# A change to a kernel

A Trainium2 kernel in raw Bass. Each change is traced through the code before it is run; then its result is given, and at the end why.

## The inputs

From the reference program:

~~~python
kernel_name = 'mk_vit_tower_d1_tok_img768_r4_859951'
~~~

The reference program's inputs, by name, type and shape:

~~~text
x: float32 [16, 3, 112, 112]
L0_tok_conv_w: float32 [192, 3, 16, 16]
L0_tok_conv_b: float32 [192]
L0_tok_pos_table: float32 [1024, 192]
L0_attn_W_Q: float32 [12, 192, 64]
L0_attn_b_Q: float32 [12, 64]
L0_attn_W_K: float32 [12, 192, 64]
L0_attn_b_K: float32 [12, 64]
L0_attn_W_V: float32 [12, 192, 64]
L0_attn_b_V: float32 [12, 64]
L0_attn_W_O: float32 [12, 64, 192]
L0_attn_b_O: float32 [192]
L0_ffn_gate_w: float32 [8, 192]
L0_ffn_w13: float32 [8, 1024, 192]
L0_ffn_w2: float32 [8, 192, 512]
L0_ffn_norm_w: float32 [8, 192]
~~~

## The kernel

This version passes the check below. Parts that the changes do not touch are left out, as marked.

~~~python
from contextlib import ExitStack
import numpy as np
import concourse.bass as bass
from concourse import mybir
IMAGES, CHANNELS, SIDE, PATCH = 16, 3, 112, 16
PER_SIDE = SIDE // PATCH
TOK = PER_SIDE * PER_SIDE
D = 192
DA, DR = 128, 64
HEADS, DH = 12, 64
QKV = HEADS * DH
HP = HEADS // 2
EXPERTS, TOPK, HID = 8, 2, 512
N = IMAGES * TOK
CAP = -(-5 * TOPK * N // (4 * EXPERTS))
GRID = 32
PT = 2 * TOK
PAIRS = IMAGES // 2
PH = 4
SLOT = 64
EVEN = TOK + 1
KC = CHANNELS * PATCH * PATCH // 128
STRIDE = 256
EROWS = (CAP + 1) // 2
EC = 2 * EROWS
JT = HID // 128
XW = D + 4
LAID = 112
ONCHIP = ((EXPERTS - 2, 1), (EXPERTS - 1, 0), (EXPERTS - 1, 1))
PARTS = 2
QUARTERS = 4
FAR = float(1 << 20)
# ... lines 33 to 39 stand in the diff
    parts = nc.dram_tensor("parts", [TOPK * N + EXPERTS * STRIDE, D], f32, kind="Internal").ap()
    with ExitStack() as ctx:
        def sb(name, shape, dt=f32):
            return ctx.enter_context(nc.sbuf_tensor(name, shape, dt))
        def sem(name):
            return ctx.enter_context(nc.semaphore(name))
# ... lines 46 to 63 stand in the diff
        filler = sb("filler", [128, 512], bf16)
        xp = sb("xp", [128, PH, KC, PT])
        h = sb("h", [PT, PAIRS, D])
# ... lines 67 to 69 left out
        qT = sb("qT", [128, HP, PH, 2, SLOT])
        kT = sb("kT", [128, HP, PH, 2, TOK])
        v = sb("v", [128, PH, QKV])
        stats = sb("stats", [PT, 2, 6])
        mv = sb("mv", [PT, 2, 2])
        ve = sb("ve", [PT, 2])
# ... lines 76 to 86 stand in the diff
        stats2 = sb("stats2", [PT, 2, 6])
        mv2 = sb("mv2", [PT, 2, 2])
        ve2 = sb("ve2", [PT, 2, 2])
        scale2 = sb("scale2", [PT, PH, 2])
        shift2 = sb("shift2", [PT, PH, 2])
        bscale = sb("bscale", [PT, PH, 2])
        row = sb("row", [PT, 2, TOPK, XW])
        top = sb("top", [PT, 2, 8])
        topi = sb("topi", [PT, 2, 8], u32)
        oneh = sb("oneh", [PT, 2, TOPK, EXPERTS])
        both = sb("both", [PT, 2, EXPERTS], bf16)
        seen = sb("seen", [PT, EXPERTS], bf16)
        gap = sb("gap", [PT, 2])
        ratio = sb("ratio", [PT, 2])
        picked = sb("picked", [PT, TOPK, EXPERTS])
        place = sb("place", [PT, TOPK])
        far = sb("far", [PT, TOPK])
        first = sb("first", [PT, 2, TOPK])
        slotf = sb("slotf", [PT, TOPK])
        slot = sb("slot", [PT, PH, TOPK], u32)
        wsum = sb("wsum", [PT, 1])
        share = sb("share", [PT, 2, TOPK])
        csum = sb("csum", [PT, 1])
        base = sb("base", [PT, PAIRS, D])
# ... lines 111 to 117 stand in the diff
        zeA = sb("zeA", [128, 2, 2, EC], f32r)
        zeR = sb("zeR", [128, 2, EC], f32r)
        tokens_row = sb("tokens_row", [EROWS, N])
# ... lines 121 to 126 left out
        hT = vflat[:, 0:2 * JT * EC].rearrange("p (j t n) -> p j t n", j=2, t=JT)
        sg = vflat[:, 2 * JT * EC:2 * JT * EC + 4 * EC].rearrange("p (k n) -> p k n", k=4)
        qflat = qT[:].rearrange("p a b c d -> p (a b c d)")
# ... lines 130 to 136 stand in the diff
        ld_w = [sem(f"ld_w{j}") for j in range(2)]
        ld_d = [sem(f"ld_d{j}") for j in range(2)]
        ld_e = [sem(f"ld_e{j}") for j in range(2)]
        y_zeroed, all_zeroed, filler_ready = (sem(x) for x in ("y_zeroed", "all_zeroed", "filler_ready"))
        conv_done, yt_done, v_done, qk_done = (sem(x) for x in ("conv_done", "yt_done", "v_done", "qk_done"))
        s_done, pt_done, z_done, wo_done = (sem(x) for x in ("s_done", "pt_done", "z_done", "wo_done"))
        h2t_done, lg_done, before_done = (sem(x) for x in ("h2t_done", "lg_done", "before_done"))
# ... lines 144 to 151 stand in the diff
        both_ready, gap_ready, ratio_ready = (sem(x) for x in ("both_ready", "gap_ready", "ratio_ready"))
        before_read, slot_ready, seen_ready, base_ready = (sem(x) for x in ("before_read", "slot_ready", "seen_ready", "base_ready"))
        scattered = [[sem(f"scattered{a}{k}") for k in range(TOPK)] for a in range(2)]
        dve_seq, pool_seq = sem("dve_seq"), sem("pool_seq")
        et_done, gu_done, down_done = sem("et_done"), sem("gu_done"), sem("down_done")
        zehi_ready, zelo_ready, sg_ready, hT_ready = (sem(x) for x in ("zehi_ready", "zelo_ready", "sg_ready", "hT_ready"))
        ehi_ready, elo_ready, toke_ready, ye_ready = (sem(x) for x in ("ehi_ready", "elo_ready", "toke_ready", "ye_ready"))
        sent = [[sem(f"sent{j}{r}") for r in range(2)] for j in range(2)]
        ld_numbers = sem("ld_numbers")
        ld_part = [[sem(f"ld_part{k}{b}") for b in range(PARTS)] for k in range(TOPK)]
        member_ready, yohi_ready, yolo_ready, combined = (sem(x) for x in ("member_ready", "yohi_ready", "yolo_ready", "combined"))
        out_ready, stored = sem("out_ready"), sem("stored")
        CA = KC // 2
        FIRST, LAST = range(PH), range(PH, PAIRS)
        block = ctx.enter_context(nc.Block())
        def conv_bank(p):
# ... lines 168 to 174 stand in the diff
            return (s + PH + 2,) if -2 <= s < 2 else ()
        def quarter(t, b):
            n = PAIRS // QUARTERS
            return t[b * n * PT:(b + 1) * n * PT, :].rearrange("(p q) d -> q p d", q=PT)
        def quarter_of(t, b):
            n = PAIRS // QUARTERS
# ... lines 181 to 190 left out
        def _(sp):
# ... lines 192 to 195 left out
            def load_slots(e, j):
                sp.dma_start(xe[:, j], slots[bass.ds(e * STRIDE, STRIDE), :].rearrange("(p two) d -> p two d", two=2)).then_inc(ld_e[j], 16)
            sp.dma_start(convw[:, 0:CA], conv_w[:, 0:CA]).then_inc(ld_conv[0], 16)
            sp.dma_start(xp[:, 0], patches[0]).then_inc(ld_x[0], 16)
            sp.dma_start(convw[:, CA:KC], conv_w[:, CA:KC]).then_inc(ld_conv[1], 16)
            for p in FIRST[1:]:
                sp.dma_start(xp[:, p], patches[p]).then_inc(ld_x[p], 16)
            for w in range(3):
                sp.dma_start(raw[:, w * 2 * QKV:(w + 1) * 2 * QKV], w_qkv[w]).then_inc(ld_qkv[w], 16)
# ... lines 205 to 218 stand in the diff
            for j in range(2):
                load_w2(j, j)
            sp.dma_start(tokens_row[:], numbers).then_inc(ld_numbers, 16)
            for a in range(2):
                for k in range(TOPK):
                    sp.wait_ge(scattered[a][k], 16 * PAIRS // 2)
# ... lines 225 to 247 left out
        def _(pe):
            mm = nc.tensor.matmul
            def conv(p):
# ... lines 251 to 255 left out
                for c in range(KC):
                    if p == 0 and c % CA == 0:
                        pe.wait_ge(ld_conv[c // CA], 16)
                    last = mm(ps[0:PT, conv_bank(p), 0:D], xp[:, p % PH, c, :], convw[:, c, :], start=(c == 0), stop=(c == KC - 1))
# ... lines 260 to 272 left out
            def values(p):
# ... lines 274 to 278 left out
                for j in range(2):
# ... lines 280 to 285 left out
                    last = mm(o, yR[:, q, :], wqkv[:, 2, 1, 1, c], start=False, stop=True)
                last.then_inc(v_done, 1)
            def queries_keys(half):
                pe.wait_ge(ylo_ready, PH * (half + 1))
                for n in range(2 * HP):
                    w, hp = n // HP, n % HP
# ... lines 292 to 304 left out
                    mm(o, wqkv[:, w, 0, 0, c], tokens(yA[:, 0]), start=True, stop=False)
                    mm(o, wqkv[:, w, 0, 0, c], tokens(yA[:, 1]), start=False, stop=False)
                    mm(o, wqkv[:, w, 1, 0, c], tokens(yA[:, 0]), start=False, stop=False)
                    mm(o, wqkv[:, w, 0, 1, c], tokens(yR[:]), start=False, stop=False)
                    mm(o, wqkv[:, w, 1, 1, c], tokens(yR[:]), start=False, stop=True).then_inc(qk_done, 1)
            def scores(p):
# ... lines 311 to 316 stand in the diff
                        pe.wait_ge(k_ready, HP * (p // PH) + max(hp + 1, 3))
                    for i in range(2):
# ... lines 319 to 325 stand in the diff
                pe.wait_ge(v_ready, p + 1)
                for hp in range(HP):
                    last = nc.tensor.transpose(ps[:, 2 + hp // 3, (hp % 3) * 128:(hp % 3 + 1) * 128],
                                               prob[:, p % 2, 2 * hp:2 * hp + 2].rearrange("p a t -> p (a t)"), ident[:])
                last.then_inc(pt_done, 1)
            def outputs(p):
                pe.wait_ge(pt_ready, p + 1)
                if p >= 1:
                    pe.wait_ge(z_ready, p)
                for hp in range(HP):
                    for i in range(2):
                        r = slice(SLOT * i, SLOT * (i + 1))
                        for a in range(2):
                            hd = 2 * hp + a
                            last = mm(ps[DH * a:DH * (a + 1), 4 + i, hp * TOK:(hp + 1) * TOK], v[r, p % PH, DH * hd:DH * (hd + 1)], probT[r, hp, a, :],
                                      start=True, stop=True)
                last.then_inc(z_done, 1)
            def project(p):
                pe.wait_ge(z_ready, p + 1)
# ... lines 345 to 356 stand in the diff
                for c in range(2):
                    last = nc.tensor.transpose(ps[0:D // 2, 6, 256 + c * PT:256 + (c + 1) * PT], h2[:, p % PH, c * D // 2:(c + 1) * D // 2], ident[0:PT, 0:PT])
                last.then_inc(h2t_done, 1)
            def logits(p):
                pe.wait_ge(h2T_ready, p + 1)
                if p >= 1:
                    pe.wait_ge(before_read, p)
                else:
                    pe.wait_ge(ylo_ready, PH + 2)
                for c in range(2):
                    last = mm(ps[0:PT, 7, 256:256 + EXPERTS], h2T[:, c, :], gatec[:, c, :], start=(c == 0), stop=(c == 1))
# ... lines 368 to 374 left out
            def bias_values():
# ... lines 376 to 380 left out
                for c in range(2):
                    last = mm(ps[0:D // 2, 7, 256:256 + EXPERTS], mean[:], gatew[:, c, :], start=(c == 0), stop=(c == 1))
                last.then_inc(bo_done, 1)
            def keep_busy(n, bank):
                for _ in range(n):
                    mm(ps[:, bank, :], filler[:, 0:128], filler[:], start=True, stop=True)
            pe.wait_ge(filler_ready, 1)
            keep_busy(8, 0)
            for p in FIRST:
                conv(p)
                if p == PH - 2:
                    pe.wait_ge(ld_columns, 16)
# ... lines 393 to 395 left out
            keep_busy(8, conv_bank(0))
            transpose_y(PH - 1)
            keep_busy(6, conv_bank(0))
# ... lines 399 to 404 stand in the diff
                if in_pairs(s + 2) and s != PH - 2:
                    scores(s + 2)
                if s in (0, 1, 2):
# ... lines 408 to 410 left out
                if in_pairs(s - 1):
                    project(s - 1)
                if in_pairs(s - 2):
# ... lines 414 to 418 left out
                if s == PH - 2:
                    transpose_y(PAIRS - 1)
                if in_pairs(s):
                    outputs(s)
                if in_pairs(s - 1):
                    transpose_h2(s - 1)
                if in_pairs(s - 2):
                    count_before(s - 2)
# ... lines 427 to 433 stand in the diff
            def transpose_x(e, j):
                for r in range(2):
                    c = r * EROWS
                    nc.tensor.transpose(ps[:, j, c:c + EROWS], xe[0:EROWS, j, r, 0:DA], ident[0:EROWS, 0:EROWS])
                    last = nc.tensor.transpose(ps[0:DR, j, EC + c:EC + c + EROWS], xe[0:EROWS, j, r, DA:D], ident[0:EROWS, 0:EROWS])
                last.then_inc(et_done, 1)
            def gate_up(e):
# ... lines 441 to 443 left out
                for jt in range(JT):
                    if e >= 1:
                        pe.wait_ge(hT_ready, JT * (e - 1) + jt + 1)
                    for u in range(2):
# ... lines 448 to 455 left out
                        last = mm(o, wsp[:, j, 1, 1, w], zeR[:, j, :], start=False, stop=True)
                    last.then_inc(gu_done, 1)
            def down(e):
# ... lines 459 to 461 left out
                for r in range(2):
# ... lines 463 to 466 left out
                    for jt in range(JT):
                        last = mm(ps[0:EROWS, 6 + r, 0:D], hT[:, j, jt, r * EROWS:(r + 1) * EROWS], w2s[:, j, jt, :],
# ... lines 469 to 474 left out
            def combine(i):
# ... lines 476 to 480 left out
                for p in range(PAIRS):
                    o = ps[0:PT, p // 2, (p % 2) * D:(p % 2 + 1) * D]
                    mm(o, member[:, i, p * PT:(p + 1) * PT], yo[:, i, 0, :], start=(i == 0 and p % 2 == 0), stop=False)
                    last = mm(o, member[:, i, p * PT:(p + 1) * PT], yo[:, i, 1, :], start=False, stop=(i == len(ONCHIP) - 1 and p % 2 == 1))
# ... lines 485 to 499 left out
        @block.scalar
        def _(act):
            A = nc.scalar.activation
# ... lines 503 to 508 stand in the diff
                A(yA[:, 0, q, :].rearrange("q (i s) -> q i s", i=2)[:, :, 0:TOK], ps[:, bank, 0:PT].rearrange("q (i t) -> q i t", i=2), ACT.Copy)
                A(yR[0:DR, q, :].rearrange("q (i s) -> q i s", i=2)[:, :, 0:TOK], ps[0:DR, bank, 128:128 + PT].rearrange("q (i t) -> q i t", i=2),
                  ACT.Copy).then_inc(yhi_ready, 1)
            def queries_keys(half, some):
                for n in some:
                    w, hp = n // HP, n % HP
                    act.wait_ge(qk_done, 2 * HP * half + n + 1)
# ... lines 516 to 522 left out
            def diagonal(p):
# ... lines 524 to 526 left out
                A(probT[:].rearrange("k (b h) a t -> k b (h a) t", b=2), ps[:, 2:4, 0:384].rearrange("k b (h q) -> k b h q", q=SLOT)[:, :, :, 0:TOK],
                  ACT.Copy).then_inc(pt_ready, 1)
            def weigh_second(p):
                act.wait_ge(gap_ready, p + 1)
                if p >= 2:
                    act.wait_ge(bscale_ready, p - 1)
# ... lines 533 to 542 stand in the diff
            def outputs(p):
# ... lines 544 to 550 stand in the diff
                    act.wait_ge(ld_rowwise, 16)
                if p >= 2:
                    for k in range(TOPK):
                        act.wait_ge(scattered[p % 2][k], 16 * (p // 2))
                A(row[:, p % 2, :, 0:D], h2[:, p % PH, None, :].to_broadcast([PT, TOPK, D]), ACT.Identity, scale=scale2[:, p % PH, 1:2],
                  bias=shift2[:, p % PH, 1:2])
                A(row[:, p % 2, :, D + 1:D + 3], tno[:, p], ACT.Copy).then_inc(row_ready, 1)
# ... lines 558 to 562 left out
            def bases_of(p):
                act.wait_ge(bscale_ready, p + 1)
                A(base[:, p, :], h2[:, p % PH, :], ACT.Identity, scale=bscale[:, p % PH, 0:1], bias=bscale[:, p % PH, 1:2]).then_inc(base_ready, 1)
            def split_hi(e, c):
                j = e % 2
                if c == 0:
                    act.wait_ge(ld_w[j], 16 * (e // 2 + 1))
                A(wsp[:, j, 0, c, :], raw13[j][:, c * W13:(c + 1) * W13], ACT.Copy).then_inc(ehi_ready, 1)
# ... lines 571 to 578 left out
            act.wait_ge(ld_columns, 16)
            act.wait_ge(all_zeroed, 1)
            queries_keys(0, range(HP))
            A(bvx[:], bv[:, :, None].to_broadcast([128, HP, PT]), ACT.Copy).then_inc(bvx_ready, 1)
            for s in STEPS:
                if in_pairs(s):
# ... lines 585 to 612 stand in the diff
            def x_hi(e):
                j = e % 2
                act.wait_ge(et_done, e + 1)
                A(zeA[:, j, 0, :], ps[:, j, 0:EC], ACT.Copy, scale=raw13[j][:, 2 * W13:2 * W13 + 1])
                A(zeR[0:DR, j, :], ps[0:DR, j, EC:2 * EC], ACT.Copy, scale=raw13[j][0:DR, 2 * W13 + 1:2 * W13 + 2]).then_inc(zehi_ready, 1)
            def silu(e, jt):
# ... lines 619 to 621 left out
                A(sg[:, jt, :], ps[:, 2 + jt, 0:EC], ACT.Silu).then_inc(sg_ready, 1)
            def weigh(e):
                j = e % 2
                act.wait_ge(toke_ready, e + 1)
                for r in range(2):
                    act.wait_ge(down_done, 2 * e + r + 1)
                    if (e, r) in ONCHIP:
                        A(yo[:, ONCHIP.index((e, r)), 0, :], ps[0:EROWS, 6 + r, 0:D], ACT.Copy, scale=cwe[:, e, r:r + 1]).then_inc(yohi_ready, 1)
                        continue
# ... lines 631 to 637 stand in the diff
                silu(0, jt)
            for e in range(EXPERTS - 2):
                for jt in range(JT):
                    silu(e + 1, jt)
                    if jt < 2:
                        split_hi(e + 2, jt)
# ... lines 644 to 653 left out
        def _(pool):
            P = nc.gpsimd
# ... lines 656 to 677 left out
            def scales2(p):
# ... lines 679 to 681 left out
                P.tensor_scalar(ve2[:, a, 0:1], mv2[:, a, 1:2], 1.0, LN_EPS, ALU.mult, ALU.add).then_inc(pool_seq, 1)
                P.tensor_scalar(ve2[:, a, 1:2], mv2[:, a, 1:2], RMS_GAIN, RMS_BIAS, ALU.mult, ALU.add).then_inc(pool_seq, 1)
                P.tensor_scalar(shift2[:, q, 0:1], mv2[:, a, 0:1], -1.0, 0.0, ALU.mult, ALU.add).then_inc(pool_seq, 1)
                pool.wait_ge(pool_seq, n + 3)
                P.tensor_tensor(scale2[:, q, :], ve2[:, a, :], mhalf[:], ALU.pow).then_inc(pool_seq, 1)
                n += 4
                pool.wait_ge(pool_seq, n)
                P.tensor_tensor(shift2[:, q, 1:2], shift2[:, q, 0:1], scale2[:, q, 1:2], ALU.mult).then_inc(scale2_ready, 1)
            def biased(p):
# ... lines 691 to 699 stand in the diff
                if p == 0:
                    pool.wait_ge(zeroed, 16 * (EXPERTS + 1))
                for k in range(TOPK):
                    P.indirect_dma_start(slots, bass.IndirectOffsetOnAxis(slot[:, p % PH, k:k + 1], 0), row[:, p % 2, k, :], None,
                                         bounds_check=EXPERTS * STRIDE - 1, oob_is_err=False).then_inc(scattered[p % 2][k], 16)
            for p in FIRST:
                norm(p)
            for s in STEPS:
                for p in embedded(s - 1):
# ... lines 709 to 724 stand in the diff
                        continue
                    pool.wait_ge(toke_ready, e + 1)
                    pool.wait_ge(ye_ready, 2 * e + r + 1)
                    P.indirect_dma_start(parts, bass.IndirectOffsetOnAxis(toke[:, e, r:r + 1], 0), ye[0:EROWS, e % 2, r, :], None,
                                         bounds_check=TOPK * N + EXPERTS * STRIDE - 1, oob_is_err=True).then_inc(sent[e % 2][r], 16)
        @block.vector
        def _(dve):
            V = nc.vector
            n = 0
            def mark(ins):
                nonlocal n
                n += 1
                ins.then_inc(dve_seq, 1)
                return n
            def then(ins):
                dve.wait_ge(dve_seq, mark(ins))
# ... lines 741 to 751 left out
            def y_lo(p):
# ... lines 753 to 756 left out
                V.tensor_tensor(two(yA[:, 1, q, :])[:, :, 0:TOK], two(ps[:, bank, 0:PT]), two(yA[:, 0, q, :].bitcast(f32))[:, :, 0:TOK], ALU.subtract)
                V.tensor_tensor(two(yR[DR:128, q, :])[:, :, 0:TOK], two(ps[0:DR, bank, 128:128 + PT]), two(yR[0:DR, q, :].bitcast(f32))[:, :, 0:TOK],
                                ALU.subtract).then_inc(ylo_ready, 1)
            def keys(half, some):
                for hp in some:
                    m = HP + hp
                    dve.wait_ge(qk_done, 2 * HP * half + m + 1)
                    o = ps[:, (0, 1, 4, 5)[m % 4], 0:2 * PH * EVEN].rearrange("q (s t) -> q s t", t=EVEN)
# ... lines 765 to 789 stand in the diff
                if in_pairs(p):
                    dve.wait_ge(wo_done, p + 1)
# ... lines 792 to 794 left out
                    V.tensor_tensor(h2[:, p % PH, :], ps[0:PT, 6, 0:D], h[:, p, :], ALU.add).then_inc(h2_ready, 1)
                if in_pairs(r):
                    dve.wait_ge(lg_done, r + 1)
                    largest = mark(V.max(top[:, a, :], lg))
                if in_pairs(p):
                    dve.wait_ge(h2_ready, p + 1)
                    if p >= 2:
                        dve.wait_ge(scale2_ready, p - 1)
                    moments = mark(V.bn_stats(stats2[:, p % 2, :], h2[:, p % PH, :]))
                if in_pairs(r):
# ... lines 805 to 811 stand in the diff
                    V.bn_aggr(mv2[:, p % 2, :], stats2[:, p % 2, :]).then_inc(mv2_ready, 1)
                if in_pairs(r):
                    dve.wait_ge(index_ready, r + 1)
                    if r >= 2:
                        dve.wait_ge(seen_ready, r - 1)
                    onehot = mark(V.tensor_tensor(oneh[:, a], eno[:], topi[:, a, 0:TOPK, None].to_broadcast([PT, TOPK, EXPERTS]), ALU.is_equal))
# ... lines 818 to 863 stand in the diff
                last = V.tensor_tensor(wsp[:, j, 1, half, :], raw13[j][:, half * W13:(half + 1) * W13], wsp[:, j, 0, half, :].bitcast(f32), ALU.subtract)
                if half:
                    last.then_inc(elo_ready, 1)
            def split_qkv(w, c):
                dve.wait_ge(whi_ready, w + 1)
                last = V.tensor_tensor(wqkv[:, w, 1, c, :], raw[:, (2 * w + c) * QKV:(2 * w + c + 1) * QKV], wqkv[:, w, 0, c, :].bitcast(f32), ALU.subtract)
                if c:
                    last.then_inc(wlo_ready, 1)
            dve.wait_ge(ld_rowwise, 16)
# ... lines 873 to 888 left out
                    split_qkv(w, c)
            dve.wait_ge(ld_columns, 16)
# ... lines 891 to 922 stand in the diff
                V.tensor_copy(cwe[:, e, :], xe[0:EROWS, j, :, D])
                V.tensor_copy(toke[:, e, :], xe[0:EROWS, j, :, D + 1]).then_inc(toke_ready, 1)
                dve.wait_ge(zehi_ready, e + 1)
                V.scalar_tensor_tensor(zeA[:, j, 1, :], ps[:, j, 0:EC], raw13[j][:, 2 * W13:2 * W13 + 1], zeA[:, j, 0, :].bitcast(f32), ALU.mult, ALU.subtract)
                V.scalar_tensor_tensor(zeR[DR:128, j, :], ps[0:DR, j, EC:2 * EC], raw13[j][0:DR, 2 * W13 + 1:2 * W13 + 2], zeR[0:DR, j, :].bitcast(f32),
                                       ALU.mult, ALU.subtract).then_inc(zelo_ready, 1)
            def gated(e, jt):
                dve.wait_ge(sg_ready, JT * e + jt + 1)
                V.tensor_tensor(hT[:, e % 2, jt, :], sg[:, jt, :], ps[:, 2 + jt, EC:2 * EC], ALU.mult).then_inc(hT_ready, 1)
# ... lines 932 to 971 left out
def kernel(x, L0_tok_conv_w, L0_tok_conv_b, L0_tok_pos_table, L0_attn_W_Q, L0_attn_b_Q, L0_attn_W_K, L0_attn_b_K,
# ... lines 973 to 975 left out
    A = np.asarray
# ... lines 977 to 985 left out
    def qkv(w):
        return parts(A(w).transpose(1, 0, 2).reshape(D, QKV))
    def head_bias(b):
        return A(b).reshape(HP, 128).T
    w13 = [np.concatenate([parts(A(L0_ffn_w13)[e].T), parts(A(L0_ffn_norm_w)[e][:, None])], axis=1) for e in range(EXPERTS)]
    blank = np.zeros((EXPERTS * STRIDE, XW), np.float32)
    blank[:, D + 1] = TOPK * N + np.arange(EXPERTS * STRIDE)
    blank[:, D + 2] = -1.0
# ... lines 994 to 1000 stand in the diff
    arrays = {
        "patches": px,
        "conv_w": A(L0_tok_conv_w).reshape(D, KC, 128).transpose(2, 1, 0),
        "w_qkv": np.stack([qkv(L0_attn_W_Q), qkv(L0_attn_W_K), qkv(L0_attn_W_V)]),
# ... lines 1005 to 1014 stand in the diff
    }
    nc = bacc.Bacc("TRN2", target_bir_lowering=False, num_devices=1)
    feed, args = {}, []
    for name, a in arrays.items():
        feed[name] = np.ascontiguousarray(a)
        args.append(nc.dram_tensor(name, feed[name].shape, mybir.dt.from_np(feed[name].dtype), kind="ExternalInput").ap())
    out = nc.dram_tensor("out", (N, D), mybir.dt.float32, kind="ExternalOutput").ap()
    vit_block(nc, *args, out)
    got = run_bass_kernel_spmd(nc, [feed], core_ids=[0])
    return got.results[0]["out"].reshape(IMAGES, TOK, D)
~~~

## The check

Each version is built for the chip and then run in the instruction-level simulator with its race detector on. The run must end, and the outputs must be finite and agree with the reference within bounds. A version can fail by a data race, a semaphore race, a deadlock, NaN or inf, wrong values, a read of memory that it has not written, or a refusal by the build. The simulator fills memory that was never written with NaN and refuses most reads of bytes that still belong to an earlier tile.

## Change 1, to the kernel above

~~~diff
--- before.py
+++ after.py
@@ -33,7 +33,7 @@
 LN_EPS, RMS_EPS = 1e-5, 1e-6
 RMS_GAIN, RMS_BIAS = 1.0 + RMS_EPS / 4, LN_EPS * RMS_EPS / 4
 IGNORE = -100000.0
-def vit_block(nc, patches, conv_w, w_qkv, w_o, w13, w2, by_column, by_row, before, blank, zeros, numbers, out):
+def vit_block(nc, patches, conv_w, w_qkv, w_o, w13, w2, by_column, by_row, before, masking, blank, zeros, numbers, out):
     f32, f32r, bf16, u32 = mybir.dt.float32, mybir.dt.float32r, mybir.dt.bfloat16, mybir.dt.uint32
     ALU, ACT, AX = mybir.AluOpType, mybir.ActivationFunctionType, mybir.AxisListType
     slots = nc.dram_tensor("slots", [EXPERTS * STRIDE, XW], f32, kind="Internal").ap()
@@ -46,18 +46,19 @@
         convw = sb("convw", [128, KC, D])
         raw = sb("raw", [128, 3 * 2 * QKV])
         wqkv = sb("wqkv", [128, 3, 2, 2, QKV], f32r)
-        wos = sb("wos", [128, 2, HP, D], f32r)
-        columns = sb("columns", [128, 128 + 3 * HP + 2 * EXPERTS + TOK])
+        wo = sb("wo", [128, HP, D])
+        columns = sb("columns", [128, 128 + 3 * HP + 2 * EXPERTS])
         ident = columns[:, 0:128]
         bq, bk, bv = (columns[:, 128 + w * HP:128 + (w + 1) * HP] for w in range(3))
         gatew = columns[0:D // 2, 128 + 3 * HP:128 + 3 * HP + 2 * EXPERTS].rearrange("q (c e) -> q c e", c=2)
-        mask = columns[:, 128 + 3 * HP + 2 * EXPERTS:]
         rowwise = sb("rowwise", [PT, 3 * D + TOPK * EXPERTS + 2 * TOPK * PAIRS])
         posb, convb, bo = (rowwise[:, w * D:(w + 1) * D] for w in range(3))
         eno = rowwise[:, 3 * D:3 * D + TOPK * EXPERTS].rearrange("q (k e) -> q k e", k=TOPK)
         tno = rowwise[:, 3 * D + TOPK * EXPERTS:].rearrange("q (p k c) -> q p k c", k=TOPK, c=2)
         earlier = sb("earlier", [PT, PT], bf16)
         ones = sb("ones", [PT, PT], bf16)
+        masks = sb("masks", [128, 128 + 3 * PT], bf16)
+        identb, causal = masks[:, 0:128], masks[:, 128:128 + 3 * PT]
         mhalf = sb("mhalf", [PT, 2])
         mean = sb("mean", [D // 2, D // 2])
         gatec = sb("gatec", [D // 2, 2, EXPERTS])
@@ -76,11 +77,11 @@
         rstd = sb("rstd", [PT, 2])
         sm = sb("sm", [128, 2, HEADS, TOK])
         prob = sb("prob", [128, 2, HEADS, SLOT])
-        smax = sb("smax", [128, 2, HEADS])
+        smax = sb("smax", [128, HEADS])
         ssum = sb("ssum", [128, 2, HEADS])
         srec = sb("srec", [128, 2, HEADS])
         probT = sb("probT", [128, HP, 2, TOK])
-        zs = sb("zs", [128, 2, 2, HP, PT], f32r)
+        zs = sb("zs", [128, 2, HP, PT])
         bvx = sb("bvx", [128, HP, PT])
         h2 = sb("h2", [PT, PH, D])
         h2T = sb("h2T", [D // 2, 2, PT])
@@ -111,7 +112,6 @@
         W13 = 2 * HID
         RAW = 2 * W13 + 2
         raw13 = [raw[:, j * RAW:(j + 1) * RAW] for j in range(2)]
-        wo = raw[:, 0:HP * D].rearrange("q (c d) -> q c d", c=HP)
         wsp = wqkv[:].rearrange("q w s c n -> q (w s c n)")[:, 0:8 * W13].rearrange("q (j s c n) -> q j s c n", j=2, s=2, c=2)
         cwe = sb("cwe", [EROWS, EXPERTS, 2])
         toke = sb("toke", [EROWS, EXPERTS, 2], u32)
@@ -130,7 +130,7 @@
         ye = qflat[:, 0:4 * D].rearrange("p (j r d) -> p j r d", j=2, r=2)
         part = sb("part", [PT, TOPK, PAIRS, D])
         ps = ctx.enter_context(nc.psum_tensor("ps", [128, 8, 512], f32))
-        ld_columns, ld_rowwise, ld_before, ld_wo, zeroed = (sem(x) for x in ("ld_columns", "ld_rowwise", "ld_before", "ld_wo", "zeroed"))
+        ld_columns, ld_rowwise, ld_before, ld_masks, ld_wo, zeroed = (sem(x) for x in ("ld_columns", "ld_rowwise", "ld_before", "ld_masks", "ld_wo", "zeroed"))
         ld_conv = [sem(f"ld_conv{j}") for j in range(2)]
         ld_x = [sem(f"ld_x{p}") for p in range(PH)]
         ld_qkv = [sem(f"ld_qkv{w}") for w in range(3)]
@@ -144,8 +144,8 @@
         h_ready, mv_ready, rstd_ready, y_ready, hb_ready = (sem(x) for x in ("h_ready", "mv_ready", "rstd_ready", "y_ready", "hb_ready"))
         yhi_ready, ylo_ready, v_ready, q_ready = (sem(x) for x in ("yhi_ready", "ylo_ready", "v_ready", "q_ready"))
         k_ready, whi_ready, wlo_ready = (sem(x) for x in ("k_ready", "whi_ready", "wlo_ready"))
-        sm_ready, smax_ready, sx_ready, exp_ready, p_ready = (sem(x) for x in ("sm_ready", "smax_ready", "sx_ready", "exp_ready", "p_ready"))
-        pt_ready, zhi_ready, z_ready, wohi_ready, wo_ready = (sem(x) for x in ("pt_ready", "zhi_ready", "z_ready", "wohi_ready", "wo_ready"))
+        sm_ready, exp_ready, p_ready = (sem(x) for x in ("sm_ready", "exp_ready", "p_ready"))
+        pt_ready, z_ready = (sem(x) for x in ("pt_ready", "z_ready"))
         h2_ready, mv2_ready, scale2_ready, index_ready = (sem(x) for x in ("h2_ready", "mv2_ready", "scale2_ready", "index_ready"))
         h2T_ready, row_ready, bscale_ready = (sem(x) for x in ("h2T_ready", "row_ready", "bscale_ready"))
         bvx_ready, bo_done, bo_ready = (sem(x) for x in ("bvx_ready", "bo_done", "bo_ready"))
@@ -168,7 +168,7 @@
             return PH + p if p < PH else 6
         def yt_bank(p):
             return p if p < PH else 7 if p < PAIRS - 2 else p % 2
-        STEPS = range(-2, PAIRS + 2)
+        STEPS = range(-2, PAIRS + 3)
         def in_pairs(p):
             return 0 <= p < PAIRS
         def embedded(s):
@@ -205,14 +205,11 @@
             for p in FIRST:
                 sp.wait_ge(conv_done, p + 1)
                 sp.dma_start(xp[:, p], patches[PH + p]).then_inc(ld_x[p], 16)
-            sp.wait_ge(wlo_ready, 1)
-            sp.dma_start(wo, w_o).then_inc(ld_wo, 16)
+            sp.dma_start(wo[:], w_o).then_inc(ld_wo, 16)
             for e in range(EXPERTS):
                 sp.dma_start(slots[e * STRIDE:(e + 1) * STRIDE, :], blank[e * STRIDE:(e + 1) * STRIDE, :]).then_inc(zeroed, 16)
             sp.dma_start(parts[0:TOPK * N, :].rearrange("(q n) d -> q (n d)", q=LAID), zeros).then_inc(zeroed, 16)
             sp.wait_ge(wlo_ready, 3)
-            sp.wait_ge(wo_ready, 1)
-            sp.wait_ge(bo_done, 1)
             for j in range(2):
                 load_w13(j, j)
             sp.wait_ge(conv_done, PAIRS)
@@ -311,6 +308,8 @@
                 if p >= 1:
                     pe.wait_ge(sm_ready, p)
                 for hp in range(HP):
+                    if hp % 3 == 0:
+                        mm(ps[:, hp // 3, 0:3 * PT], identb, causal, start=True, stop=False)
                     if p % PH == 0:
                         if hp == 0:
                             pe.wait_ge(q_ready, HP * (p // PH + 1))
@@ -319,7 +318,7 @@
                         c = (hp % 3) * PT + i * TOK
                         for a in range(2):
                             r = slice(DH * a, DH * (a + 1))
-                            last = mm(ps[r, hp // 3, c:c + TOK], qT[r, hp, p % PH, i, :], kT[r, hp, p % PH, i, :], start=True, stop=True)
+                            last = mm(ps[r, hp // 3, c:c + TOK], qT[r, hp, p % PH, i, :], kT[r, hp, p % PH, i, :], start=False, stop=(hp % 3 == 2 and i == 1))
                 last.then_inc(s_done, 1)
             def transpose_p(p):
                 pe.wait_ge(p_ready, p + 1)
@@ -345,12 +344,8 @@
                 if p >= 1:
                     pe.wait_ge(h2T_ready, p)
                 pe.wait_ge(h_ready, PAIRS - 1 if p == 0 else PAIRS)
-                if p == 0:
-                    pe.wait_ge(wo_ready, 1)
                 for c in range(HP):
-                    mm(ps[0:PT, 6, 0:D], zs[:, p % 2, 0, c, :], wos[:, 0, c, :], start=(c == 0), stop=False)
-                    mm(ps[0:PT, 6, 0:D], zs[:, p % 2, 0, c, :], wos[:, 1, c, :], start=False, stop=False)
-                    last = mm(ps[0:PT, 6, 0:D], zs[:, p % 2, 1, c, :], wos[:, 0, c, :], start=False, stop=(c == HP - 1))
+                    last = mm(ps[0:PT, 6, 0:D], zs[:, p % 2, c, :], wo[:, c, :], start=(c == 0), stop=(c == HP - 1))
                 last.then_inc(wo_done, 1)
             def transpose_h2(p):
                 pe.wait_ge(h2_ready, p + 1)
@@ -399,6 +394,7 @@
             pe.wait_ge(all_zeroed, 1)
             queries_keys(0)
             pe.wait_ge(ld_before, 16)
+            pe.wait_ge(ld_masks, 16)
             for s in STEPS:
                 if in_pairs(s):
                     transpose_p(s)
@@ -427,7 +423,7 @@
                 for p in embedded(s):
                     conv(p)
                 if s >= PAIRS - 1:
-                    keep_busy((6, 4, 22)[s - PAIRS + 1], 3)
+                    keep_busy((6, 6, 6, 18)[s - PAIRS + 1], 3)
                 if s == PH - 2:
                     queries_keys(1)
                     scores(s + 2)
@@ -503,6 +499,7 @@
             act.dma_start(columns[:], by_column).then_inc(ld_columns, 16)
             act.dma_start(rowwise[:], by_row).then_inc(ld_rowwise, 16)
             act.dma_start(earlier[:], before).then_inc(ld_before, 16)
+            act.dma_start(masks[:], masking).then_inc(ld_masks, 16)
             def y_hi(p):
                 act.wait_ge(yt_done, p + 1)
                 q, bank = p % PH, yt_bank(p)
@@ -533,10 +530,10 @@
                 act.wait_ge(scale2_ready, p + 1)
                 A(ratio[:, p % 2:p % 2 + 1], gap[:, p % 2:p % 2 + 1], ACT.Exp, scale=scale2[:, p % PH, 0:1]).then_inc(ratio_ready, 1)
             def exponentials(p):
-                act.wait_ge(sx_ready, p + 1)
+                act.wait_ge(sm_ready, p + 1)
                 if p >= 2:
                     act.wait_ge(pt_done, p - 1)
-                A(prob[:, p % 2, :, 0:TOK], sm[:, p % 2], ACT.Exp).then_inc(exp_ready, 1)
+                A(prob[:, p % 2, :, 0:TOK], sm[:, p % 2], ACT.Exp, scale=DH ** -0.5).then_inc(exp_ready, 1)
             def values(p):
                 act.wait_ge(v_done, p + 1)
                 A(v[:, p % PH, :].rearrange("r (j n) -> r j n", j=2), ps[:, 2:4, 0:384], ACT.Copy).then_inc(v_ready, 1)
@@ -544,7 +541,7 @@
                 act.wait_ge(z_done, p + 1)
                 if p >= 2:
                     act.wait_ge(wo_done, p - 1)
-                A(zs[:, p % 2, 0].rearrange("q h (i t) -> q i h t", i=2), ps[:, 4:6, 0:HP * TOK].rearrange("q i (h t) -> q i h t", t=TOK), ACT.Copy).then_inc(zhi_ready, 1)
+                A(zs[:, p % 2].rearrange("q h (i t) -> q i h t", i=2), ps[:, 4:6, 0:HP * TOK].rearrange("q i (h t) -> q i h t", t=TOK), ACT.Copy).then_inc(z_ready, 1)
             def rows(p):
                 act.wait_ge(scale2_ready, p + 1)
                 if p == 0:
@@ -585,28 +582,28 @@
                     diagonal(s)
                 if s in (0, 1, 2):
                     y_hi(PH + s)
-                if in_pairs(s - 3):
-                    bases_of(s - 3)
                 if in_pairs(s - 2):
                     rows(s - 2)
-                if in_pairs(s - 2):
-                    weigh_second(s - 2)
+                if s in (PAIRS - 2, PAIRS - 1):
+                    split_hi(s - PAIRS + 2, 0)
+                if in_pairs(s + 2) and s != PH - 2:
+                    exponentials(s + 2)
                 if in_pairs(s + 1):
                     values(s + 1)
-                if s == -2:
-                    act.wait_ge(ld_wo, 16)
-                    A(wos[:, 0], wo, ACT.Copy).then_inc(wohi_ready, 1)
-                if in_pairs(s + 2) and s != PH - 2:
-                    exponentials(s + 2)
                 if s == PH - 2:
                     y_hi(PAIRS - 1)
                 if in_pairs(s):
                     outputs(s)
+                if s == PAIRS:
+                    split_hi(1, 1)
                 if in_pairs(s - 1):
                     transposed_h2(s - 1)
-                if s in (PAIRS - 2, PAIRS - 1):
-                    for c in range(2):
-                        split_hi(s - PAIRS + 2, c)
+                if in_pairs(s - 2):
+                    weigh_second(s - 2)
+                if in_pairs(s - 3):
+                    bases_of(s - 3)
+                if s == PAIRS - 2:
+                    split_hi(0, 1)
                 if s == PH - 2:
                     queries_keys(1, range(HP))
                     exponentials(s + 2)
@@ -631,7 +628,6 @@
                     if e >= 2:
                         act.wait_ge(sent[j][r], 16 * (e // 2))
                     A(ye[0:EROWS, j, r, :], ps[0:EROWS, 6 + r, 0:D], ACT.Copy, scale=cwe[:, e, r:r + 1]).then_inc(ye_ready, 1)
-            bases_of(PAIRS - 1)
             for e in range(2):
                 x_hi(e)
             for jt in range(JT):
@@ -691,9 +687,6 @@
                 pool.wait_ge(y_ready, p + 1)
                 pool.wait_ge(bo_ready, 1)
                 P.tensor_tensor(h[:, p, :], h[:, p, :], bo[:], ALU.add).then_inc(hb_ready, 1)
-            def shift(p):
-                pool.wait_ge(smax_ready, p + 1)
-                P.tensor_tensor(sm[:, p % 2], sm[:, p % 2], smax[:, p % 2, :, None].to_broadcast([128, HEADS, TOK]), ALU.subtract).then_inc(sx_ready, 1)
             def scatter(p):
                 pool.wait_ge(row_ready, p + 1)
                 pool.wait_ge(slot_ready, p + 1)
@@ -709,16 +702,13 @@
                     norm(p)
                 if in_pairs(s):
                     biased(s)
-                if in_pairs(s + 2) and s != PH - 2:
-                    shift(s + 2)
+                if in_pairs(s - 3):
+                    scatter(s - 3)
                 if in_pairs(s - 1):
                     scales2(s - 1)
                 if in_pairs(s - 2):
                     pool.wait_ge(before_done, s - 1)
                     P.tensor_tensor(seen[:], seen[:], both[:, s % 2, :], ALU.add).then_inc(seen_ready, 1)
-                    scatter(s - 2)
-                if s == PH - 2:
-                    shift(s + 2)
             for e in range(EXPERTS):
                 for r in range(2):
                     if (e, r) in ONCHIP:
@@ -765,25 +755,20 @@
                     V.tensor_scalar(kT[:, hp].rearrange("q p i t -> q (p i) t"), o[:, :, 0:TOK], bk[:, hp:hp + 1], None, ALU.add).then_inc(k_ready, 1)
             def soften(p):
                 a = p % 2
+                masked = ps[:, 0:2, 0:3 * PT].rearrange("q b (h t) -> q b h t", t=TOK)
+                largest = smax[:].rearrange("q (b h) -> q b h", b=2)
                 dve.wait_ge(s_done, p + 1)
+                then(V.reduce_max(largest, masked, AX.X))
                 if p >= 2:
                     dve.wait_ge(exp_ready, p - 1)
-                for b in range(2):
-                    last = V.scalar_tensor_tensor(sm[:, a, 6 * b:6 * b + 6, :], ps[:, b, 0:3 * PT].rearrange("q (h t) -> q h t", t=TOK), DH ** -0.5,
-                                                  mask[:, None, :].to_broadcast([128, 6, TOK]), ALU.mult, ALU.add)
-                last.then_inc(sm_ready, 1)
-                dve.wait_ge(sm_ready, p + 1)
-                V.reduce_max(smax[:, a, :], sm[:, a], AX.X).then_inc(smax_ready, 1)
+                V.tensor_tensor(sm[:, a].rearrange("q (b h) t -> q b h t", b=2), masked, largest[:, :, :, None].to_broadcast([128, 2, 6, TOK]),
+                                ALU.subtract).then_inc(sm_ready, 1)
             def normalise(p):
                 a = p % 2
                 dve.wait_ge(exp_ready, p + 1)
                 then(V.reduce_sum(ssum[:, a, :], prob[:, a, :, 0:TOK], AX.X))
                 then(V.reciprocal(srec[:, a, :], ssum[:, a, :]))
                 V.tensor_tensor(prob[:, a, :, 0:TOK], prob[:, a, :, 0:TOK], srec[:, a, :, None].to_broadcast([128, HEADS, TOK]), ALU.mult).then_inc(p_ready, 1)
-            def outputs_lo(p):
-                dve.wait_ge(zhi_ready, p + 1)
-                V.tensor_tensor(zs[:, p % 2, 1].rearrange("q h (i t) -> q i h t", i=2), ps[:, 4:6, 0:HP * TOK].rearrange("q i (h t) -> q i h t", t=TOK),
-                                zs[:, p % 2, 0].rearrange("q h (i t) -> q i h t", i=2).bitcast(f32), ALU.subtract).then_inc(z_ready, 1)
             def residual_and_choose(p, r):
                 a = r % 2
                 lg = ps[0:PT, 7, 256:256 + EXPERTS]
@@ -805,7 +790,7 @@
                     dve.wait_ge(dve_seq, largest)
                     if r >= 2:
                         dve.wait_ge(ratio_ready, r - 1)
-                    V.tensor_tensor(gap[:, a:a + 1], top[:, a, 1:2], top[:, a, 0:1], ALU.subtract).then_inc(gap_ready, 1)
+                    V.tensor_scalar(gap[:, a:a + 1], top[:, a, 1:2], top[:, a, 0:1], None, ALU.subtract).then_inc(gap_ready, 1)
                     V.max_index(topi[:, a, :], top[:, a, :], lg).then_inc(index_ready, 1)
                 if in_pairs(p):
                     dve.wait_ge(dve_seq, moments)
@@ -818,46 +803,34 @@
                     V.tensor_scalar(first[:, a, :], topi[:, a, 0:TOPK], float(STRIDE), None, ALU.mult)
                     dve.wait_ge(dve_seq, onehot)
                     V.tensor_tensor(both[:, a, :], oneh[:, a, 0, :], oneh[:, a, 1, :], ALU.add).then_inc(both_ready, 1)
-                    dve.wait_ge(ratio_ready, r + 1)
-                    then(V.tensor_scalar(wsum[:], ratio[:, a:a + 1], 1.0, None, ALU.add))
-                    then(V.reciprocal(share[:, a, 0:1], wsum[:]))
-                    then(V.tensor_tensor(share[:, a, 1:2], share[:, a, 0:1], ratio[:, a:a + 1], ALU.mult))
-            def place_and_normalise(r, z, p):
-                a, q, b = r % 2, r % PH, p % 2
-                if in_pairs(r):
-                    dve.wait_ge(before_done, r + 1)
-                    V.tensor_tensor(picked[:], oneh[:, a], ps[0:PT, 7, 264:264 + EXPERTS][:, None, :].to_broadcast([PT, TOPK, EXPERTS]), ALU.mult).then_inc(before_read, 1)
-                if in_pairs(z):
-                    outputs_lo(z)
-                if in_pairs(r):
-                    dve.wait_ge(before_read, r + 1)
-                    placed = mark(V.reduce_sum(place[:], picked[:], AX.X))
-                if in_pairs(p):
-                    dve.wait_ge(exp_ready, p + 1)
-                    summed = mark(V.reduce_sum(ssum[:, b, :], prob[:, b, :, 0:TOK], AX.X))
-                if in_pairs(r):
-                    dve.wait_ge(dve_seq, placed)
-                    V.tensor_scalar(far[:], place[:], float(CAP), FAR, ALU.is_ge, ALU.mult)
-                    slotted = mark(V.tensor_tensor(slotf[:], first[:, a, :], place[:], ALU.add))
-                if in_pairs(p):
-                    dve.wait_ge(dve_seq, summed)
-                    inverse = mark(V.reciprocal(srec[:, b, :], ssum[:, b, :]))
-                if in_pairs(r):
-                    if r >= 2:
-                        for k in range(TOPK):
-                            dve.wait_ge(scattered[a][k], 16 * (r // 2))
-                    weighted = mark(V.scalar_tensor_tensor(row[:, a, :, D], place[:], float(CAP), share[:, a, :], ALU.is_lt, ALU.mult))
-                    dve.wait_ge(dve_seq, slotted)
-                    V.tensor_tensor(slot[:, q, :], slotf[:], far[:], ALU.add).then_inc(slot_ready, 1)
-                if in_pairs(p):
-                    dve.wait_ge(dve_seq, inverse)
-                    V.tensor_tensor(prob[:, b, :, 0:TOK], prob[:, b, :, 0:TOK], srec[:, b, :, None].to_broadcast([128, HEADS, TOK]), ALU.mult).then_inc(p_ready, 1)
-                if in_pairs(r):
-                    dve.wait_ge(dve_seq, weighted)
-                    then(V.reduce_sum(csum[:], row[:, a, :, D], AX.X))
-                    dve.wait_ge(scale2_ready, r + 1)
-                    V.tensor_scalar(bscale[:, q, 0:1], csum[:], scale2[:, q, 0:1], 1.0, ALU.mult, ALU.add)
-                    V.scalar_tensor_tensor(bscale[:, q, 1:2], csum[:], scale2[:, q, 0:1], shift2[:, q, 0:1], ALU.mult, ALU.mult).then_inc(bscale_ready, 1)
+            def place_rows(r):
+                a, q = r % 2, r % PH
+                dve.wait_ge(before_done, r + 1)
+                V.tensor_tensor(picked[:], oneh[:, a], ps[0:PT, 7, 264:264 + EXPERTS][:, None, :].to_broadcast([PT, TOPK, EXPERTS]), ALU.mult).then_inc(before_read, 1)
+                dve.wait_ge(ratio_ready, r + 1)
+                total = mark(V.tensor_scalar(wsum[:], ratio[:, a:a + 1], 1.0, None, ALU.add))
+                dve.wait_ge(before_read, r + 1)
+                placed = mark(V.reduce_sum(place[:], picked[:], AX.X))
+                dve.wait_ge(dve_seq, total)
+                halves = mark(V.reciprocal(share[:, a, 0:1], wsum[:]))
+                dve.wait_ge(dve_seq, placed)
+                V.tensor_scalar(far[:], place[:], float(CAP), FAR, ALU.is_ge, ALU.mult)
+                slotted = mark(V.tensor_tensor(slotf[:], first[:, a, :], place[:], ALU.add))
+                dve.wait_ge(dve_seq, halves)
+                shared = mark(V.tensor_scalar(share[:, a, 1:2], ratio[:, a:a + 1], share[:, a, 0:1], None, ALU.mult))
+                if r >= 2:
+                    for k in range(TOPK):
+                        dve.wait_ge(scattered[a][k], 16 * (r // 2))
+                dve.wait_ge(dve_seq, slotted)
+                filed = mark(V.tensor_tensor(slot[:, q, :], slotf[:], far[:], ALU.add))
+                dve.wait_ge(dve_seq, shared)
+                V.scalar_tensor_tensor(row[:, a, :, D], place[:], float(CAP), share[:, a, :], ALU.is_lt, ALU.mult).then_inc(slot_ready, 1)
+                dve.wait_ge(dve_seq, filed)
+                dve.wait_ge(slot_ready, r + 1)
+                then(V.reduce_sum(csum[:], row[:, a, :, D], AX.X))
+                dve.wait_ge(scale2_ready, r + 1)
+                V.tensor_scalar(bscale[:, q, 0:1], csum[:], scale2[:, q, 0:1], 1.0, ALU.mult, ALU.add)
+                V.scalar_tensor_tensor(bscale[:, q, 1:2], csum[:], scale2[:, q, 0:1], shift2[:, q, 0:1], ALU.mult, ALU.mult).then_inc(bscale_ready, 1)
             def split_lo(e, half):
                 j = e % 2
                 dve.wait_ge(ehi_ready, 2 * e + half + 1)
@@ -891,32 +864,39 @@
             dve.wait_ge(all_zeroed, 1)
             keys(0, range(HP))
             for s in STEPS:
+                if s == PH - 1:
+                    normalise(PH)
+                if in_pairs(s - 3):
+                    place_rows(s - 3)
                 if in_pairs(s + 2) and s != PH - 2:
                     soften(s + 2)
-                if s == -2:
-                    dve.wait_ge(wohi_ready, 1)
-                    V.tensor_tensor(wos[:, 1], wo, wos[:, 0].bitcast(f32), ALU.subtract).then_inc(wo_ready, 1)
                 for p in embedded(s - 1):
                     norm(p)
-                if s == PH - 1:
-                    normalise(PH)
                 if s == -1:
                     dve.wait_ge(bo_done, 1)
                     V.tensor_tensor(bo[:], ps[0:PT, 7, 0:D], bo[:], ALU.add)
                     V.tensor_tensor(gatec[:], gatew, ps[0:D // 2, 7, None, 256:256 + EXPERTS].to_broadcast([D // 2, 2, EXPERTS]), ALU.subtract).then_inc(bo_ready, 1)
                 if s in (0, 1, 2):
                     y_lo(PH + s)
+                if s == PAIRS - 1:
+                    split_lo(0, 0)
                 residual_and_choose(s - 1, s - 2)
                 if s == PH - 2:
                     y_lo(PAIRS - 1)
-                place_and_normalise(s - 2, s, s + 2 if s != PH - 2 else PAIRS)
+                if in_pairs(s + 2) and s != PH - 2:
+                    normalise(s + 2)
                 for p in embedded(s):
                     embed(p)
-                if s in (PAIRS - 2, PAIRS - 1):
-                    split_lo(0, s - PAIRS + 2)
+                if s == PAIRS - 1:
+                    split_lo(0, 1)
                 if s == PH - 2:
                     keys(1, range(HP))
                     soften(s + 2)
+            dve.wait_ge(v_done, PAIRS)
+            for k in range(TOPK):
+                dve.wait_ge(scattered[1][k], 16 * PAIRS // 2)
+            for half in range(2):
+                split_lo(1, half)
             def x_lo(e):
                 j = e % 2
                 dve.wait_ge(ld_e[j], 16 * (e // 2 + 1))
@@ -994,7 +974,7 @@
     row_of = np.arange(TOPK * N, dtype=np.float32).reshape(TOPK, PAIRS, PT).transpose(2, 1, 0)
     number = np.stack([row_of, row_of % N], axis=-1).reshape(PT, 2 * TOPK * PAIRS)
     causal = np.zeros((128, TOK), np.float32)
-    tri = np.where(np.arange(TOK)[:, None] >= np.arange(TOK), 0.0, IGNORE)
+    tri = np.where(np.arange(TOK)[:, None] >= np.arange(TOK), 0.0, IGNORE * DH ** 0.5)
     causal[0:TOK], causal[SLOT:SLOT + TOK] = tri, tri
     gate = np.zeros((128, 2 * EXPERTS), np.float32)
     gate[0:D // 2] = A(L0_ffn_gate_w).T.reshape(2, D // 2, EXPERTS).transpose(1, 0, 2).reshape(D // 2, 2 * EXPERTS)
@@ -1005,10 +985,11 @@
         "w_o": A(L0_attn_W_O).reshape(HP, 128, D).transpose(1, 0, 2),
         "w13": np.stack(w13),
         "w2": A(L0_ffn_w2).transpose(0, 2, 1).reshape(EXPERTS, JT, 128, D).transpose(0, 2, 1, 3),
-        "by_column": np.concatenate([np.eye(128, dtype=np.float32), head_bias(L0_attn_b_Q), head_bias(L0_attn_b_K), head_bias(L0_attn_b_V), gate, causal], axis=1),
+        "by_column": np.concatenate([np.eye(128, dtype=np.float32), head_bias(L0_attn_b_Q), head_bias(L0_attn_b_K), head_bias(L0_attn_b_V), gate], axis=1),
         "by_row": np.concatenate([pos, rows(L0_tok_conv_b), rows(L0_attn_b_O), rows(np.tile(np.arange(EXPERTS, dtype=np.float32), TOPK)),
                                   number], axis=1),
         "before": np.triu(np.ones((PT, PT), np.float32), 1).astype(mybir.dt.np(mybir.dt.bfloat16)),
+        "masking": np.concatenate([np.eye(128), np.tile(causal, (1, 2 * 3))], axis=1).astype(mybir.dt.np(mybir.dt.bfloat16)),
         "blank": blank,
         "zeros": np.zeros((LAID, TOPK * N * D // LAID), np.float32),
         "numbers": np.broadcast_to(np.arange(N, dtype=np.float32), (EROWS, N)),
~~~

### Trace

1. Hunks in order.
- The signature gains `masking`. `wos` becomes fp32 `wo`, its own tensor, and the mask leaves `columns`. `masks` (bf16) brings `identb` and `causal`.
- `smax` becomes single-buffered. `zs` loses its hi/lo axis and becomes fp32. The `wo` view of `raw` goes.
- `ld_masks` is added; `smax_ready`, `sx_ready`, `zhi_ready`, `wohi_ready` and `wo_ready` go. `STEPS` ends at PAIRS + 3.
- SP loads `wo` with no wait, and `load_w13` drops two waits.
- PE: a mask matmul opens banks 0 and 1 in `scores`, score matmuls use `start=False`, `project` uses one matmul per c, `ld_masks` is waited on, and the `keep_busy` tuple changes.
- ACT: loads masks, `exponentials` waits `sm_ready` and scales, `outputs` increments `z_ready`, and the step order changes.
- Pool: `shift` goes and `scatter` moves to s-3.
- DVE: `soften` is rewritten, `outputs_lo` goes, `gap` uses `tensor_scalar`, `place_rows` replaces the merged helper, and the order and tail change.
- Host: scaled mask and a `masking` array.

2. Shapes. TOK = 49, PT = 98, so `causal` is 294 wide, and `np.tile(causal, (1, 6))` gives 6*49 = 294. `masks` is 128+294 = 422 columns. The output `ps[:, hp // 3, 0:294]` fits a bank of 512. In bytes per partition, `wo` adds 4608 and removed `wos` gives 9216; `zs` falls from 9408 to 4704; `masks` adds 844. SBUF use shrinks. The matmul reads SBUF and writes fp32 PSUM, which is legal.

3. Does the group arithmetic hold? The mask matmul has `start=True` over all 128 partitions and columns 0:294, once per bank at hp 0 and hp 3. The Trainium skill's PSUM page says a `first_mm` write sets the bits and later matmuls without it add. Each score block of 49 columns then adds onto the mask. The mask is IGNORE*8 before the exp scale of 1/8, so the softmax is unchanged. The values close.

4. What orders the mask matmul against earlier users of banks 0 and 1? New order in `scores(p)`:
`if hp % 3 == 0: mm(ps[:, hp // 3, 0:3 * PT], identb, causal, start=True, stop=False)`
comes before
`pe.wait_ge(q_ready, HP * (p // PH + 1))` and `pe.wait_ge(k_ready, HP * (p // PH) + max(hp + 1, 3))`.
The earlier users are the `queries_keys` outputs. DVE reads them in `keys` as `o = ps[:, (0, 1, 4, 5)[m % 4], 0:2 * PH * EVEN]`, with m = 6+hp and width 400. Readers by hp: 0 → m 6, bank 4; 1 → m 7, bank 5; 2 → m 8, bank 0; 3 → m 9, bank 1; 4 → m 10, bank 4; 5 → m 11, bank 5.
So bank 0 is free only at k_ready 3 and bank 1 only at k_ready 4. That is exactly what `max(hp + 1, 3)` supplied at hp 0 and hp 3.

5. First trip, s = -2. PE runs `queries_keys(0)`, waits `ld_before` and `ld_masks`, skips `transpose_p`, and enters `scores(0)`. With p = 0 there is no `sm_ready` wait. At hp = 0 the mask matmul goes into bank 0, columns 0:294. Waits inside `queries_keys` at its start of each n are partly left out. Four-bank reuse requires n = 10 to follow the read of m 6 and n = 11 the read of m 7, so k_ready 2. The printed lines give nothing for m 8. DVE's `keys` with hp = 2 may then still be reading bank 0, columns 0:400, as PE writes it. At hp = 3 the mask matmul goes into bank 1 with only k_ready 3 known from hp 0 to 2, while `keys` with hp = 3 reads bank 1 and raises the count to 4. Here `ld_masks` and `ld_before` come from ACT DMAs and say nothing of DVE.

6. Middle trip, s = PH-2 = 2. PE does `queries_keys(1)` then `scores(4)`. It waits `sm_ready` 4, which is `soften(3)`; DVE issued that before `keys(1, range(HP))`. So this wait does not cover reads of m 8 and 9 in half 1 either. k_ready 9 and 10 are waited on only after the mask matmuls. The same pair recurs. For p not divisible by 4, `sm_ready >= p` covers the previous `soften` reads, since its last PSUM read is the incrementing `tensor_tensor`. Those trips close.

7. `soften`: `then(V.reduce_max(largest, masked, AX.X))` orders `smax` before the subtract. The single buffer has only DVE users: its next write waits `s_done` p + 1, and `scores(p)` before that waited `sm_ready` p, which the previous subtract raises; the write of `sm` waits `exp_ready >= p - 1`. This closes.

8. `wo`: does PE wait `ld_wo`? The ACT wait is removed. `bias_values` has its opening lines left out. The old `sp.wait_ge(bo_done, 1)` before overwriting `raw` shows it read `wo`, so a wait there is plausible but unseen. No finding is drawn.

9. `place_rows`: `filed` precedes the `row` write that raises `slot_ready`, on one DVE queue, which the Trainium skill calls strict FIFO; `csum` waits both. Pool's `scatter` also needs `row_ready`. `scatter(p)` and `place_rows(p)` sit at s = p+3, and `rows(p)` at s = p+2 waits on scatters of p-2, issued at s = p+1. There is no cycle. `bases_of(7)` falls at s = 10, inside `STEPS`. The `keep_busy` indices 0..3 match s 7..10.

10. `wsp` over `wqkv`: half j = 1 spans columns 4096:8192. The hi part, 4096:6144, lies in w = 1, whose last reader is `queries_keys(1)`. The lo part, from 6144, lies in w = 2, and DVE waits `v_done` 8 first. `split_hi` order stays (0,0), (0,1), (1,0), (1,1), matching `ehi_ready` counts. This closes.

11. Weighing. The build looks acceptable and no cycle was found. In steps 4 to 6 the mask matmuls enter banks 0 and 1 before the waits that release them from DVE's key reads. Timing may let the values survive, but nothing orders the pair, and the PSUM page asks for a guard by bank. It is met at the first step, before any output. The remaining doubt is the hidden lines of `queries_keys`, which would need waits stronger than bank reuse requires. The forecast is a data race on PSUM.

Verdict before the run: it fails with a data race (chance of passing: 12 in 100).

### Result

The version failed with a data race.

~~~text
PsumBankConflict: PSUM bank conflict (core 0): DVE READ(ps) and the earlier PE WRITE(ps) both use PSUM bank 0, partitions 0-31, and nothing orders them: the earlier instruction is PE instruction #115 and engine DVE is only synchronized with PE instructions through #99.
Prior Instruction I-297 :  PE Matmult wait:S[ld_masks]>=16 out=[dt.float32@ps_set:[[4096, 128], [1, 294]]] in=[dt.bfloat16@masks_set+128:[[422, 128], [1, 294]], dt.bfloat16@masks_set:[[422, 128], [1, 128]]] start_tensor_calc=True stop_tensor_calc=False tile_size=(128, 128) tile_position=(0, 0) 
Current Instruction I-2594 : DVE TensorScalarPtr wait:S[qk_done]>=9 out=[dt.float32@kT_set+784:[[2352, 128], [1, 392]]] in=[dt.float32@ps_set:[[4096, 128], [50, 8], [1, 49]], dt.float32@columns_set+136:[[162, 128], [1, 1]]] op0=AluOpType.add reverse0=False op1=AluOpType.bypass reverse1=False apply_transpose=False is_tensor_scalar_addr=False is_scalar_tensor_tensor=False is_tensor_tensor_scan=False negate_second_output=False  update:S[k_ready]++1
~~~

## Trying a fix

Steps 4 and 5 found this: PE instruction #115, the mask matmul `I-297` into bank 0, follows only `ld_masks`. DVE's `I-2594`, waiting `qk_done` 9, is `keys` with hp = 2, which raises `k_ready` to 3. The mask must follow that wait; bank 1 likewise needs 4.

~~~diff
--- before.py
+++ after.py
@@ -309,10 +309,10 @@
                     pe.wait_ge(sm_ready, p)
                 for hp in range(HP):
-                    if hp % 3 == 0:
-                        mm(ps[:, hp // 3, 0:3 * PT], identb, causal, start=True, stop=False)
                     if p % PH == 0:
                         if hp == 0:
                             pe.wait_ge(q_ready, HP * (p // PH + 1))
                         pe.wait_ge(k_ready, HP * (p // PH) + max(hp + 1, 3))
+                    if hp % 3 == 0:
+                        mm(ps[:, hp // 3, 0:3 * PT], identb, causal, start=True, stop=False)
                     for i in range(2):
                         c = (hp % 3) * PT + i * TOK
~~~

At p = 0 the masks now follow `k_ready` 3 and 4, at p = 4 they follow 9 and 10, so the key reads of banks 0 and 1 are finished. Other p keep the `sm_ready` wait. No count or space changes, and the only instructions newly behind the waits are the mask matmuls, which raise no semaphore, so no new cycle arises. The remaining risk is a fault that the early stop hid, in the reordered tail or behind left-out waits. Chance of passing: 80 in 100.

The patched version failed with a data race.

~~~text
RaceCondition: Single-core race (core 0)
WRITE(wqkv) without proper synchronization with prior op WRITE(wqkv) which is DVE instruction #280, but this WRITE is only synchronized with DVE instructions through #277.
Prior Instruction I-3120 : DVE TensorTensor wait:S[ehi_ready]>=3 out=[dt.float32r@wqkv_set+6144:[[9216, 128], [1, 1024]]] in=[dt.float32@raw_set+2050:[[4608, 128], [1, 1024]], dt.float32@wqkv_set+4096:[[9216, 128], [1, 1024]]] op=AluOpType.subtract 
Current Instruction I-3127 : DVE TensorTensor wait:S[ehi_ready]>=3 out=[dt.float32r@wqkv_set+6144:[[9216, 128], [1, 1024]]] in=[dt.float32@raw_set+2050:[[4608, 128], [1, 1024]], dt.float32@wqkv_set+4096:[[9216, 128], [1, 1024]]] op=AluOpType.subtract 
~~~

### A second try, on top of the first

The bank conflict is gone; a second fault that it hid now shows. Prior `I-3120` is DVE #280, the current write is `I-3127`, and DVE is synchronized with itself only through #277. Both wait `ehi_ready` 3 = 2*1 + 0 + 1 and write 1024 columns of `wqkv` from 6144, so both are `split_lo(1, 0)`. The change adds one such call in the loop after the steps. The kernel's steps called only `split_lo(0, ...)`, so the other call likely stands in the unchanged left-out tail. A second pair would also raise `elo_ready` twice for expert 1, so a wait between the writes would not suffice. The printed loop has to go. The `v_done` and `scattered` waits stay: the tail's write into w = 2 must still follow `values(7)`.

~~~diff
--- before.py
+++ after.py
@@ -896,6 +896,4 @@
             for k in range(TOPK):
                 dve.wait_ge(scattered[1][k], 16 * PAIRS // 2)
-            for half in range(2):
-                split_lo(1, half)
             def x_lo(e):
                 j = e % 2
~~~

One `split_lo(1, half)` pair should remain, so the two writes no longer meet and `elo_ready` rises once per expert. It still waits `ehi_ready` 3 and 4, which ACT supplies at s = 7 and 8, and follows `v_done` 8. The kept waits are met by `scatter(7)` at s = 10, so no cycle is seen. The risk is that the left-out tail differs from what the message suggests, or that a later fault was hidden. Chance of passing: 77 in 100.

The patched version passed the check.

The run confirms both hunks together; it tests neither alone, and the patched version was not run on a chip. It cures both faults, and the bf16 mask stays. Only the printed loop that repeated the split is given up. That a left-out call remains was inferred from two identical writes. The kept `v_done` and `scattered` waits are likely redundant: `residual_and_choose(7, 6)` already waits `wo_done` 8, which follows `v_done` 8, and `x_lo` waits `ld_e`, loaded after `scattered`. No other printed place needs mending.

## Why change 1 failed

The rule is the Trainium skill's PSUM page's: guard by bank and quadrant, since a TensorE write overlapping a VectorE read raises `PSUM_COLLISION` and spoils data. A chip is thus exposed whenever DVE lags; whether the two overlap in time was not run. Even without an overlap, a mask that lands first replaces keys in columns 0:294 that DVE has not yet read. Before the change the score matmuls, the first writers there, stood behind the `k_ready` wait.

The second fault is of another kind: a step moved to a new place must leave its old one. Two writes to the same bytes of `wsp` need an order that the check can see. The message shows that the check asks this of two instructions on one DVE queue too, so it does not take queue order in place of a wait. The semaphore also counts the step: with a second pair, `elo_ready` runs one ahead, and a later wait for a given expert's low half could pass too early.

The trace in hindsight. Steps 4 and 5 decided the first run: they found the bank 0 pair that stopped it. Step 5 rested on left-out waits in `queries_keys`; the result settles that no hidden wait orders this pair. The bank 1 pair at hp = 3 and the second round at s = 2 (thresholds 9 and 10) were reported by no run, but the same move covers them. Step 8 left the PE wait on `ld_wo` open; no message answers it, and the patched version passed with those lines untouched. Step 10 was wrong to close the split of expert 1: it checked which readers of `wqkv` had finished and that the `ehi_ready` counts matched, but not whether the new tail repeated a call. The printed steps before the change hold no `split_lo(1, ...)`, yet that kernel passed, which already pointed to a left-out one. The second run showed the repeat once the bank conflict no longer stopped the check.

To carry over. When a matmul is added to open an accumulation group, check that it stands behind every wait that freed the bank for the old first writer, and map each wait value to the read it covers, bank by bank. When a change issues at a new place a call that should run once, find where the old program issued it and check that it is gone.
